# A change to a kernel

A Trainium2 kernel in raw Bass. Each change is traced through the code before it is run; then its result is given, and at the end why.

## The inputs

From the reference program:

~~~python
kernel_name = 'mk_decoder_preln_d2_seqx_r8_1dfb91'
~~~

The reference program's inputs, by name, type and shape:

~~~text
x: float32 [8, 128, 128]
ctx_1024: float32 [8, 128, 128]
mask_Bx1xSxS2_ik1: int32 [8, 1, 128, 128]
L0_attn_W_in: float32 [128, 128]
L0_attn_W_val: float32 [128, 128]
L0_attn_W_q: float32 [128, 128]
L0_attn_W_mix: float32 [4, 128]
L0_attn_W_rout: float32 [128, 128]
L0_attn_W_up: float32 [128, 128]
L0_attn_W_gate: float32 [128, 128]
L0_attn_W_down: float32 [128, 128]
L0_attn_logit_decay: float32 [4, 32]
L0_attn_initial_state: float32 [4, 32]
L0_xattn_Wq: float32 [128, 128]
L0_xattn_bq: float32 [128]
L0_xattn_Wk: float32 [128, 128]
L0_xattn_bk: float32 [128]
L0_xattn_Wv: float32 [128, 128]
L0_xattn_bv: float32 [128]
L0_xattn_Wo: float32 [128, 128]
L0_xattn_bo: float32 [128]
L0_ffn_router_w: float32 [16, 128]
L0_ffn_bias: float32 [16]
L0_ffn_gate_w: float32 [16, 128, 128]
L0_ffn_up_w: float32 [16, 128, 128]
L0_ffn_down_w: float32 [16, 128, 128]
L0_ffn_sh_gate_w: float32 [128, 256]
L0_ffn_sh_up_w: float32 [128, 256]
L0_ffn_sh_down_w: float32 [256, 128]
L1_attn_lt_w_in: float32 [384, 128]
L1_attn_lt_b_in: float32 [384]
L1_attn_lt_w_out: float32 [128, 128]
L1_attn_lt_b_out: float32 [128]
L1_attn_st_w_in: float32 [384, 128]
L1_attn_st_b_in: float32 [384]
L1_attn_st_w_out: float32 [128, 128]
L1_attn_st_b_out: float32 [128]
L1_attn_protos: float32 [8, 128]
L1_attn_fus_w: float32 [128, 256]
L1_attn_fus_b: float32 [128]
L1_ffn_centroids: float32 [8, 128]
L1_ffn_W1: float32 [8, 128, 512]
L1_ffn_b1: float32 [8, 512]
L1_ffn_W2: float32 [8, 512, 128]
L1_ffn_b2: float32 [8, 128]
~~~

## The kernel

This version passes the check below. Parts that the changes do not touch are left out, as marked.

~~~python
from contextlib import ExitStack
import concourse.bass as bass
from concourse import mybir
F32 = mybir.dt.float32
F16 = mybir.dt.float16
BF16 = mybir.dt.bfloat16
I32 = mybir.dt.int32
ALU = mybir.AluOpType
ACT = mybir.ActivationFunctionType
X = mybir.AxisListType.X
B, S, D = 8, 128, 128
H, HD = 16, 8
G, J = 4, 4
SLOT = 32
SPLIT_ROWS = 24
MAX_SCALE = 256.0
BIG = float(2 ** 100)
EPS = 1e-5
NS = 4
E0, E0ALL = 16, 18
E1, FC1 = 8, 4
HALF = 4
SEGS = 8
PAD = 8
SENTINEL, TAKEN = -3e38, 3e38
class Pair:
    def __init__(self, kind, i, n, norm):
        self.kind, self.i, self.n, self.norm = kind, i, n, norm
def one(ap):
    return ap.rearrange("p a n -> p (a n)")
def program(nc, A, out):
    ctx = ExitStack()
    with ctx:
        def sb(name, shape, dt=F32):
            return ctx.enter_context(nc.sbuf_tensor(name, shape, dt))
        def pb(name, cols):
            return ctx.enter_context(nc.psum_tensor(name, [128, cols], F32))
        def sem(name):
            return ctx.enter_context(nc.semaphore(name))
        x_all = sb("x_all", [128, B, D])
        xn = sb("xn", [128, HALF, D])
        xnT_all = sb("xnT_all", [128, B * S])
        xnT = sb("xnT", [128, 2 * S])
        stats = sb("stats", [128, HALF, 6])
        mv = sb("mv", [128, HALF, 2])
        ln_var = sb("ln_var", [128, HALF])
        guess = sb("guess", [128, HALF])
        newton = sb("newton", [128, HALF])
        rstd = sb("rstd", [128, HALF])
        eps = sb("eps", [128, 1])
        ident = sb("ident", [128, 128])
        ident_h = sb("ident_h", [128, 128], F16)
        ident_b = sb("ident_b", [128, 128], BF16)
        ones_f = sb("ones_f", [128, 128])
        ones_h = sb("ones_h", [1, 128], F16)
        rope = sb("rope", [128, 512])
        small = sb("small", [128, 24])
        wa = sb("wa", [128, 7 * D + NS])
        decay_in = sb("decay_in", [128, 2])
        wb = sb("wb", [128, 6 * D])
        wd = sb("wd", [128, 10 * D + SEGS])
        bias_in = sb("bias_in", [1, 2176])
        bias_hi = sb("bias_hi", [1, 2176], F16)
        bias_lo = sb("bias_lo", [1, 2176], F16)
        lt_bo = sb("lt_bo", [128, 1])
        r_w = sb("r_w", [128, E0 + E1])
        r_bias = sb("r_bias", [128, E0])
        b2_sb = sb("b2_sb", [E1, D])
# ... lines 69 to 77 left out
        ctx_tok = sb("ctx_tok", [128, 2, D])
        mask_in = sb("mask_in", [128, 2, S], I32)
        qkv = sb("qkv", [128, 2, 3 * D])
        rope_c = sb("rope_c", [128, 2 * D])
# ... lines 82 to 130 left out
        w0 = sb("w0", [128, 2, 3 * 128])
        silu_h = sb("silu_h", [128, 2, 512])
        gated = sb("gated", [128, 2, 512])
        w1 = sb("w1", [128, 2, 2 * 512 + FC1])
        hid = sb("hid", [128, 2, FC1, 512])
        sc = [pb("sc0", 1024), pb("sc1", 1024)]
        bk4, bk5, bk6, bk7 = (pb(f"bk{n}", 512) for n in (4, 5, 6, 7))
        bk7h = bk7[:, :].bitcast(F16)
        bank_a, bank_b = sc[0][:, 0:512], sc[0][:, 512:1024]
        bank_c, bank_d = sc[1][:, 0:512], sc[1][:, 512:1024]
        AV = bk6[:, 0:H * 17].rearrange("p (h c) -> p h c", c=17)
        ld_x, ld_wa, ld_wb, ld_const, ld_ctx_t, ld_ctx, ld_mask = (
            sem(n) for n in ("ld_x", "ld_wa", "ld_wb", "ld_const", "ld_ctx_t", "ld_ctx", "ld_mask"))
        wait_held = sem("wait_held")
        ld_w0 = [sem("ld_w0a"), sem("ld_w0b")]
        ld_w1 = [sem("ld_w1a"), sem("ld_w1b")]
        stored = sem("stored")
        ready, made = sem("ready"), sem("made")
        ln_step, ln_guess, xn_done, xnT_ps, xnT_sb, x_done, x_end = (
            sem(n) for n in ("ln_step", "ln_guess", "xn_done", "xnT_ps", "xnT_sb", "x_done", "x_end"))
        a_mix_ps, a_mix, a_mixT, a_sub, a_exp, a_proj, a_sig, a_silu, a_upd, a_scan, a_upg, a_qs, a_rs, a_read, a_out = (
            sem("a_" + n) for n in ("mix_ps", "mix", "mixT", "sub", "exp", "proj", "sig", "silu", "upd", "scan",
                                    "upg", "qs", "rs", "read", "out"))
        qk_ps, v_ps, rope_m, rope_rd, qkv_sb, v_sb = (
            sem(n) for n in ("qk_ps", "v_ps", "rope_m", "rope_rd", "qkv_sb", "v_sb"))
        u_hi, u_lo, u_stack_ps, u_qkT, u_s, u_max, u_mhi, u_m, u_qm_ps, u_qmT = (
            sem("u_" + n) for n in ("hi", "lo", "stack_ps", "qkT", "s", "max", "mhi", "m", "qm_ps", "qmT"))
        u_st, u_exp, u_phi_a, u_phi_d, u_plo_d, u_plo_p, u_vhi, u_vlo, u_av, u_rsum, u_norm, u_ao = (
            sem("u_" + n) for n in ("st", "exp", "phi_a", "phi_d", "plo_d", "plo_p", "vhi", "vlo", "av", "rsum",
                                    "norm", "ao"))
        aoT_ps, aoT_sb, o_ps = (sem(n) for n in ("aoT_ps", "aoT_sb", "o_ps"))
        d_seg_ps, d_seg, d_cnt_ps, d_ab, d_segT_ps, d_segT, d_long_ps, d_long, d_short_ps, d_lx, d_short, d_shT_ps, d_shT, e_mask, e_q, e_any = (
            sem(n) for n in ("d_seg_ps", "d_seg", "d_cnt_ps", "d_ab", "d_segT_ps", "d_segT", "d_long_ps", "d_long",
                             "d_short_ps", "d_lx", "d_short", "d_shT_ps", "d_shT", "e_mask", "e_q", "e_any"))
        r_ps, r_low, r_exp, r_step, gT_ps, gT_sb, b2_ps, b2_add = (
            sem(n) for n in ("r_ps", "r_low", "r_exp", "r_step", "gT_ps", "gT_sb", "b2_ps", "b2_add"))
        c_gu, c_silu, c_act, c_y, c_acc = (sem("c_" + n) for n in ("gu", "silu", "act", "y", "acc"))
        f_h, f_gelu, f_y, f_acc = (sem("f_" + n) for n in ("h", "gelu", "y", "acc"))
        XN_B, XN_C, XN_D, XN_F = 8, 16, 24, 40
        XT_B, XT_C, XT_D, XT_F = 2, 6, 8, 12
        LN_B, LN_C, LN_D, LN_F = 2, 6, 8, 16
        UNITS_D = 8
        AO_D = 4
        OUT_B = 4
        OUT_D = 6
        def cross(i):
            return Pair("cross", i, 2 * i, None)
        def long(j):
            first = isinstance(j, int) and j == 0
            return Pair("long", j, UNITS_D if first else UNITS_D - 2 + 6 * j, 0 if first else 2 * j - 1)
        def given(j):
            last = isinstance(j, int) and j == B // 2 - 1
            return Pair("given", j, UNITS_D + 22 if last else UNITS_D + 6 + 6 * j, 7 if last else 2 * j + 2)
        def segment(j):
            first = isinstance(j, int) and j == 0
            return Pair("segment", j, UNITS_D + 2 if first else UNITS_D + 2 + 6 * j, None)
        def parts(p, s):
            if p.kind == "given":
                return xn[:, 2 + s, :], ctx_tok[:, s, :], ctx_tok[:, s, :]
            return qkv[:, s, 0:D], qkv[:, s, D:2 * D], qkv[:, s, 2 * D:]
        def attention_b(engine, stage):
            stage(cross(0), None)
            with engine.Fori(1, B // 2) as i:
                stage(cross(i), cross(i - 1))
            stage(None, cross(B // 2 - 1))
        def attention_de(engine, stage):
            stage(long(0), None)
            stage(segment(0), long(0))
            with engine.Fori(1, B // 2) as j:
                stage(long(j), segment(j - 1))
                stage(given(j - 1), long(j))
                stage(segment(j), given(j - 1))
            last = B // 2 - 1
            stage(None, segment(last))
            stage(given(last), None)
            stage(None, given(last))
        B_QK, B_V, B_O = 0, 512, 640
        B_LT, B_ST, B_STO, B_FUS = 768, 1152, 1536, 1664
        def seq(b):
            return one(x_all[:, bass.ds(b, 1), :]) if not isinstance(b, int) else x_all[:, b, :]
        block = ctx.enter_context(nc.Block())
        @block.sync
        def _(sp):
            sp.dma_start(x_all[:, :, :], A["x"].rearrange("b s d -> s b d")).then_inc(ld_x, 16)
            sp.dma_start(ident[:, :], A["ident"]).then_inc(ld_const, 16)
            sp.dma_start(wa[:, :], A["wa"]).then_inc(ld_wa, 16)
            sp.dma_start(decay_in[:, :], A["decay"]).then_inc(ld_wa, 16)
            sp.dma_start(bias_in[:, :], A["bias"]).then_inc(ld_const, 16)
            sp.dma_start(small[:, :], A["small"]).then_inc(ld_const, 16)
            sp.dma_start(wb[:, :], A["wb"]).then_inc(ld_wb, 16)
            sp.dma_start(rope[:, :], A["rope"]).then_inc(ld_wb, 16)
            sp.dma_start(wd[:, :], A["wd"]).then_inc(ld_wb, 16)
            sp.dma_start(lt_bo[:, :], A["lt_bo"]).then_inc(ld_wb, 16)
            sp.dma_start(r_w[:, :], A["r_w"]).then_inc(ld_wb, 16)
            sp.dma_start(r_bias[:, :], A["r_bias"].partition_broadcast(128)).then_inc(ld_wb, 16)
            sp.dma_start(b2_sb[:, :], A["b2"]).then_inc(ld_wb, 16)
            def load_ctx_t(i):
                sp.dma_start(ctxT[:, :, :], A["ctx_t"][bass.ds(i, 1)].rearrange("a d b s -> (a d) b s")
                             if not isinstance(i, int) else A["ctx_t"][i]).then_inc(ld_ctx_t, 16)
            load_ctx_t(0)
            with sp.Fori(1, B // 2) as i:
                sp.wait_ge(v_ps, 2 * i)
                load_ctx_t(i)
            for e in range(2):
                sp.dma_start(w0[:, e, :], A["w0"][e]).then_inc(ld_w0[e], 16)
            with sp.Fori(1, E0ALL // 2) as p:
                for slot in range(2):
                    sp.wait_ge(c_y, 4 * p - 2 + 2 * slot)
                    sp.dma_start(w0[:, slot, :], A["w0"][bass.ds(2 * p + slot, 1)].rearrange("a d n -> (a d) n"))\
                      .then_inc(ld_w0[slot], 16)
            def load_pair(i):
                pick = (lambda a: a[i]) if isinstance(i, int) else (
                    lambda a: a[bass.ds(i, 1)].rearrange("a d b s -> (a d) b s"))
                sp.dma_start(ctx_tok[:, :, :], pick(A["ctx"])).then_inc(ld_ctx, 16)
                sp.dma_start(mask_in[:, :, :], pick(A["mask"])).then_inc(ld_mask, 16)
            load_pair(0)
            for e in range(2):
                sp.dma_start(w1[:, e, :], A["w1"][e]).then_inc(ld_w1[e], 16)
            with sp.Fori(1, B // 2) as i:
                sp.wait_ge(u_vlo, UNITS_D + 2 + 6 * i)
                load_pair(i)
            with sp.Fori(1, E1 // 2) as p:
                for slot in range(2):
                    sp.wait_ge(f_y, 4 * p - 2 + 2 * slot)
                    sp.dma_start(w1[:, slot, :], A["w1"][bass.ds(2 * p + slot, 1)].rearrange("a d n -> (a d) n"))\
                      .then_inc(ld_w1[slot], 16)
            sp.wait_ge(f_acc, 2 * E1)
            sp.dma_start(out.rearrange("b s d -> s b d"), x_all[:, :, :]).then_inc(stored, 16)
            sp.wait_ge(stored, 16)
        @block.gpsimd
        def _(pool):
            pool.memset(eps[:, :], EPS).then_inc(ready, 1)
            pool.memset(ones_f[:, :], 1.0)
            pool.memset(ones_h[:, :], 1.0)
            pool.memset(q_stack[:, :, :], 0.0)
            pool.memset(k_stack[:, :, :], 0.0).then_inc(ready, 1)
            pool.memset(v_split[:, :, :, 2 * HD:], 1.0)
            pool.memset(ranked[:, :, E0:], SENTINEL)
            pool.memset(ranked1[:, :, E1:], SENTINEL)
            pool.memset(comb[:, E0:, :], 1.0)
            pool.memset(seg_ab[:, :, :, SEGS + 1:], 0.0)
            pool.memset(seg_ab[:, :, 0, SEGS:SEGS + 1], 1.0)
            pool.memset(seg_ab[:, :, 1, SEGS:SEGS + 1], -BIG)
            pool.wait_ge(ready, 2)
            pool.memset(k_stack[:, :, :].rearrange("p s (h c) -> p s h c", c=SLOT)[:, :, :, 24:26], MAX_SCALE)\
                .then_inc(ready, 1)
            heads = lambda a: a.rearrange("p (h c) -> p h c", c=HD)
            def stage(p, q):
                if p:
                    for s in range(2):
                        qq, kk, _ = parts(p, s)
                        qs = q_stack[:, s, :].rearrange("p (h c) -> p h c", c=SLOT)
                        ks = k_stack[:, s, :].rearrange("p (h c) -> p h c", c=SLOT)
                        pool.wait_ge(u_hi, p.n + s + 1)
                        pool.tensor_tensor(qs[:, :, 16:24], heads(qq), qs[:, :, 0:8], ALU.subtract)
                        pool.tensor_tensor(ks[:, :, 8:16], heads(kk), ks[:, :, 0:8], ALU.subtract).then_inc(u_lo, 1)
                if q:
                    for s in range(2):
                        pool.wait_ge(u_phi_d, q.n + s + 1)
                        pool.tensor_tensor(p_lo[:, s, 1, :], probs[:, s, 1, :], p_hi[:, s, 1, :], ALU.subtract)\
                            .then_inc(u_plo_p, 1)
                if p:
                    for s in range(2):
                        _, _, v = parts(p, s)
                        pool.wait_ge(u_vhi, p.n + s + 1)
                        pool.tensor_tensor(v_split[:, s, :, HD:2 * HD], heads(v), v_split[:, s, :, 0:HD],
                                           ALU.subtract).then_inc(u_vlo, 1)
            attention_b(pool, stage)
            attention_de(pool, stage)
        @block.scalar
        def _(act):
            def evac_xT(dst, src, count):
                act.wait_ge(xnT_ps, count)
                act.activation(dst, src, ACT.Copy).then_inc(xnT_sb, 1)
            def rsqrt(group, count):
                act.wait_ge(ln_step, 6 * group + 2)
                act.activation(ln_var[:, 0:count], mv[:, 0:count, 1], ACT.Ln, bias=eps[:, 0:1]).then_inc(ln_guess, 1)
                act.wait_ge(ln_guess, 2 * group + 1)
                act.activation(guess[:, 0:count], ln_var[:, 0:count], ACT.Exp, scale=-0.5).then_inc(ln_guess, 1)
            act.wait_ge(ready, 1)
            rsqrt(0, 4)
            rsqrt(1, 4)
            evac_xT(xnT_all[:, 0:512], bk4[:, :], 1)
            evac_xT(xnT_all[:, 512:1024], bk5[:, :], 2)
            act.wait_ge(a_sub, 1)
            act.activation(mix_e[:, :, :], mix_e[:, :, :], ACT.Exp).then_inc(a_exp, 1)
            act.wait_ge(ld_wa, 32)
            act.activation(decay[:, :], decay_in[:, 0:1], ACT.Sigmoid)
            for h in range(2):
                act.wait_ge(a_proj, h + 1)
                act.activation(wg[:, h * 512:(h + 1) * 512], (bank_a, bank_b)[h], ACT.Sigmoid).then_inc(a_sig, 1)
            for k, (dst, banks) in enumerate(((cand, (bank_c, bank_d)), (local_gate, (bk4[:, :], bk5[:, :])))):
                for h in range(2):
                    act.wait_ge(a_proj, 3 + 2 * k + h)
                    act.activation(dst[:, h * 512:(h + 1) * 512], banks[h], ACT.Silu).then_inc(a_silu, 1)
            for h in range(2):
                act.wait_ge(a_qs, h + 1)
                act.activation(wg[:, h * 512:(h + 1) * 512], wg[:, h * 512:(h + 1) * 512], ACT.Silu)\
                   .then_inc(a_rs, 1)
            def exps(n, s):
                for half in range(2):
                    act.wait_ge(u_st, 2 * n + half + 1)
                    act.activation(probs[:, s, half, :], sc[half][:, :], ACT.Exp, scale=HD ** -0.5).then_inc(u_exp, 1)
            def probs_high(n, s):
                act.wait_ge(u_exp, 2 * n + 1)
                act.activation(p_hi[:, s, 0, :], probs[:, s, 0, :], ACT.Copy).then_inc(u_phi_a, 1)
            def inputs(p):
                for s in range(2):
                    if p.kind == "cross":
                        act.wait_ge(v_ps, p.n + s + 1)
                        act.wait_ge(u_vlo, p.n) if not isinstance(p.n, int) else None
                        act.activation(qkv[:, s, 2 * D:], bk6[:, 384:512], ACT.Copy).then_inc(v_sb, 1)
                    elif p.kind != "given":
                        act.wait_ge(qk_ps, 8 + 4 * p.i + (2 if p.kind == "segment" else 0) + s + 1)
                        act.wait_ge(u_vlo, p.n)
                        act.activation(qkv[:, s, :], bk5[:, 0:384], ACT.Copy).then_inc(qkv_sb, 1)
                if p.kind == "segment":
                    act.wait_ge(d_segT_ps, p.i + 1)
                    act.activation(segT[:, :, :, :].rearrange("p s a t -> p (s a t)"),
                                   bk7h[:, 0:512].bitcast(BF16), ACT.Copy).then_inc(d_segT, 1)
            def stacks(n, s):
                act.wait_ge(u_stack_ps, n + 1)
                act.activation(qkT[:, s, :, :].rearrange("p a b -> p (a b)"), bk7h, ACT.Copy).then_inc(u_qkT, 1)
            def stacks_m(n, s):
                act.wait_ge(u_qm_ps, n + 1)
                act.activation(qmT[:, s, :, :].rearrange("p a b -> p (a b)"), bk7h[:, 0:512], ACT.Copy)\
                   .then_inc(u_qmT, 1)
            def evac_ao(count, kind):
                act.wait_ge(aoT_ps, count + 1)
                act.activation(aoT[:, kind, :, :].rearrange("p s t -> p (s t)"), bk4[:, 256:512], ACT.Copy)\
                   .then_inc(aoT_sb, 1)
            def outputs(q):
                if q.kind == "cross":
                    evac_ao(q.i, 0)
                elif q.kind == "long":
                    evac_ao(AO_D + 2 * q.i, 0)
                elif q.kind == "segment":
                    evac_ao(AO_D + 2 * q.i + 1, 1)
                    for s in range(2):
                        act.wait_ge(d_long_ps, 2 * q.i + s + 1)
                        act.activation(longT[:, s, :], bk5[:, 0:128], ACT.Identity, bias=lt_bo[:, 0:1])\
                           .then_inc(d_long, 1)
                        act.wait_ge(d_shT_ps, 2 * q.i + s + 1)
                        act.activation(shortT[:, s, :], bk5[:, 256:384], ACT.Copy).then_inc(d_shT, 1)
            def stage(p, q):
                if q:
                    exps(q.n, 0)
                if p and p.kind != "segment":
                    rsqrt(LN_B + p.i if p.kind == "cross" else LN_D + p.norm, 2)
                    if p.kind != "given":
                        evac_xT(xnT[:, :], bk4[:, 0:256], (XT_B if p.kind == "cross" else XT_D) + p.i + 1)
                if q:
                    exps(q.n + 1, 1)
                if p:
                    inputs(p)
                for s in range(2):
                    if q:
                        probs_high(q.n + s, s)
                    if p:
                        stacks(p.n + s, s)
                if p:
                    for s in range(2):
                        stacks_m(p.n + s, s)
                if q:
                    outputs(q)
            attention_b(act, stage)
            rsqrt(LN_C, 4)
            rsqrt(LN_C + 1, 4)
            evac_xT(xnT_all[:, 0:512], bk4[:, :], XT_C + 1)
            evac_xT(xnT_all[:, 512:1024], bk5[:, :], XT_C + 2)
            act.wait_ge(r_low, 1)
            act.activation(sg[:, :, :], sg[:, :, :], ACT.Exp, scale=-1.0)\
               .then_inc(r_exp, 1)
            def silu(n, k):
                act.wait_ge(c_gu, n + 1)
                act.activation(silu_h[:, k % 2, :], (bank_a, bank_b)[k % 2], ACT.Silu).then_inc(c_silu, 1)
            silu(0, 0)
            silu(1, 1)
            with act.Fori(0, E0ALL // 2 - 1) as p:
                for k in range(4):
                    silu(4 * p + 2 + k, k)
            for k in range(2):
                silu(2 * E0ALL - 2 + k, k)
            attention_de(act, stage)
            rsqrt(LN_F, 4)
            rsqrt(LN_F + 1, 4)
            evac_xT(xnT_all[:, 0:512], bk4[:, :], XT_F + 1)
            evac_xT(xnT_all[:, 512:1024], bk5[:, :], XT_F + 2)
            act.wait_ge(r_low, 2)
            act.activation(sg[:, :, 0:E1], sg[:, :, 0:E1], ACT.Exp, scale=-1.0)\
               .then_inc(r_exp, 1)
            for h in range(2):
                act.wait_ge(gT_ps, h + 1)
                act.activation(gatesT[:, h * 512:(h + 1) * 512], (bk6, bk7)[h][0:E1, :], ACT.Copy).then_inc(gT_sb, 1)
            def gelu(n, k):
                slot = k // 2
                for fc in range(FC1):
                    act.wait_ge(f_h, 4 * n + fc + 1)
                    act.activation(hid[:, k % 2, fc, :], (bank_a, bank_b, bank_c, bank_d)[fc], ACT.Gelu,
                                   bias=w1[:, slot, 1024 + fc:1025 + fc]).then_inc(f_gelu, 1)
            with act.Fori(0, E1 // 2) as p:
                for k in range(4):
                    gelu(4 * p + k, k)
        @block.tensor
        def _(pe):
            def transposes(dst, first, count, group):
                for k in range(count):
                    pe.wait_ge(xn_done, first + k + 1)
                    mm = pe.transpose(dst[:, k * 128:(k + 1) * 128], xn[:, k, :], ident[:, :])
                mm.then_inc(xnT_ps, 1)
            def add_bias(dst, at, width):
                pe.matmul(dst, ones_h[:, :], bias_hi[:, at:at + width], start=True, stop=True)
                return pe.matmul(dst, ones_h[:, :], bias_lo[:, at:at + width], start=False, stop=True,
                                 skip_group_check=True)
            pe.wait_ge(ld_const, 48)
            transposes(bk4[:, :], 0, 4, 0)
            transposes(bk5[:, :], 4, 4, 1)
            pe.wait_ge(ld_wa, 32)
            W = {name: wa[:, k * D:(k + 1) * D] for k, name in
                 enumerate(("in", "val", "gate", "q", "up", "rout", "down"))}
            for b in range(B):
                if b % HALF == 0:
                    pe.wait_ge(xnT_sb, b // HALF + 1)
                mm = pe.matmul(bk6[:, NS * b:NS * b + NS], xnT_all[:, b * S:(b + 1) * S], wa[:, 7 * D:],
                               start=True, stop=True)
            mm.then_inc(a_mix_ps, 1)
            def project(bank, name, h):
                pe.matmul(bank, W[name], xnT_all[:, h * 512:(h + 1) * 512], start=True, stop=True)\
                  .then_inc(a_proj, 1)
# ... lines 460 to 462 left out
            project(bank_d, "val", 1)
            project(bk4[:, :], "gate", 0)
            project(bk5[:, :], "gate", 1)
            for h in range(2):
# ... lines 467 to 486 left out
            def stack_T(n, s):
                pe.wait_ge(u_lo, n + 1)
                for g in range(G):
                    pe.transpose(bk7h[:, g * 128:(g + 1) * 128], q_stack[:, s, g * 128:(g + 1) * 128], ident_h[:, :])
                for g in range(G):
                    mm = pe.transpose(bk7h[:, 512 + g * 128:640 + g * 128], k_stack[:, s, g * 128:(g + 1) * 128],
                                      ident_h[:, :])
                mm.then_inc(u_stack_ps, 1)
# ... lines 495 to 507 left out
            def heads(s, half, rows, stationary, moving, mask, swap):
                if mask:
                    for jj in range(2):
                        mask_pass(sc[half][:, jj * 512:(jj + 1) * 512], s, mask, swap)
                for g in range(G):
                    for jj in range(2):
                        r = slice(32 * (2 * half + jj), 32 * (2 * half + jj) + rows)
                        mm = pe.matmul(sc[half][:, jj * 512 + g * 128:jj * 512 + (g + 1) * 128],
                                       stationary(r, g), moving(r, g), start=not mask, stop=True,
                                       skip_group_check=bool(mask))
                return mm
            def scores(p, q, s):
                n = p.n + s
                mask = p.kind if p.kind in ("segment", "given") else None
                pe.wait_ge(u_qkT, n + 1)
                for half in range(2):
                    if s == 1:
                        pe.wait_ge(u_max, 2 * n - 1 + half)
                    elif q:
                        pe.wait_ge(u_exp, 2 * q.n + 3 + half)
                    heads(s, half, SPLIT_ROWS, lambda r, g: qkT[r, s, g, :], lambda r, g: qkT[r, s, 4 + g, :],
                          mask, False).then_inc(u_s, 1)
            def stack_maxima(n, s):
                pe.wait_ge(u_m, n + 1)
                if s == 1:
                    pe.wait_ge(u_qmT, n)
                for g in range(G):
                    mm = pe.transpose(bk7h[:, g * 128:(g + 1) * 128], q_stack[:, s, g * 128:(g + 1) * 128],
                                      ident_h[:, :])
                mm.then_inc(u_qm_ps, 1)
            def scores_T(q, s):
                n = q.n + s
                mask = q.kind if q.kind in ("segment", "given") else None
                pe.wait_ge(u_qmT, n + 1)
                for half in range(2):
                    if s == 1:
                        pe.wait_ge(u_exp, 2 * n - 1 + half)
                    heads(s, half, SLOT, lambda r, g: qkT[r, s, 4 + g, :], lambda r, g: qmT[r, s, g, :],
                          mask, True).then_inc(u_st, 1)
# ... lines 547 to 563 left out
            def inputs(p):
                if p.kind == "cross":
                    pe.wait_ge(ld_ctx_t, 16 * p.i + 16)
                    pe.wait_ge(xnT_sb, XT_B + p.i + 1)
                    for s in range(2):
                        if s == 1:
# ... lines 570 to 582 left out
                elif p.kind in ("long", "segment"):
                    at, bias, count = (0, B_LT, 4 * p.i) if p.kind == "long" else (3, B_ST, 4 * p.i + 2)
                    pe.wait_ge(xnT_sb, XT_D + p.i + 1)
                    for s in range(2):
                        if s == 1:
                            pe.wait_ge(qkv_sb, count + s)
                        add_bias(bk5[:, 0:384], bias, 384)
                        pe.matmul(bk5[:, 0:384], xnT[:, s * S:(s + 1) * S], wd[:, at * D:(at + 3) * D],
                                  start=False, stop=True, skip_group_check=True).then_inc(qk_ps, 1)
                    if p.kind == "segment":
# ... lines 593 to 606 left out
                        pe.wait_ge(d_segT, p.i + 1)
                else:
                    pe.wait_ge(e_mask, p.i + 1)
            def outputs(q):
                if q.kind == "given":
                    return
                for s in range(2):
                    pe.wait_ge(u_ao, q.n + s + 1)
                    mm = pe.transpose(bk4[:, 256 + 128 * s:384 + 128 * s], ao[:, s, :], ident[:, :])
                mm.then_inc(aoT_ps, 1)
                if q.kind == "cross":
                    pe.wait_ge(aoT_sb, q.i + 1)
                    for s in range(2):
                        add_bias(bk5[:, 128 * s:128 * s + 128], B_O, 128)
                        mm = pe.matmul(bk5[:, 128 * s:128 * s + 128], aoT[:, 0, s, :], wb[:, 5 * D:], start=False,
                                       stop=True, skip_group_check=True)
                    mm.then_inc(o_ps, 1)
                if q.kind == "segment":
                    pe.wait_ge(aoT_sb, AO_D + 2 * q.i + 2)
                    for s in range(2):
                        c = 2 * q.i + s
                        if s == 1:
                            pe.wait_ge(x_done, OUT_D + c)
                        pe.matmul(bk5[:, 0:128], wd[:, 6 * D:7 * D], aoT[:, 0, s, :], start=True, stop=True)\
                          .then_inc(d_long_ps, 1)
                        add_bias(bk4[:, 0:128], B_STO, 128)
                        pe.matmul(bk4[:, 0:128], aoT[:, 1, s, :], wd[:, 7 * D:8 * D], start=False, stop=True,
                                  skip_group_check=True).then_inc(d_short_ps, 1)
                        pe.wait_ge(d_short, c + 1)
                        pe.wait_ge(d_long, c + 1)
                        pe.transpose(bk5[:, 256:384], short[:, s, :], ident[:, :]).then_inc(d_shT_ps, 1)
                        pe.wait_ge(d_shT, c + 1)
                        add_bias(bk5[:, 128:256], B_FUS, 128)
                        pe.matmul(bk5[:, 128:256], longT[:, s, :], wd[:, 8 * D:9 * D], start=False, stop=False,
                                  skip_group_check=True)
                        pe.matmul(bk5[:, 128:256], shortT[:, s, :], wd[:, 9 * D:10 * D], start=False, stop=True,
                                  skip_group_check=True).then_inc(o_ps, 1)
            def stage(p, q):
                if q:
                    scores_T(q, 0)
                if p and p.kind == "cross":
                    transposes(bk4[:, 0:256], XN_B + p.n, 2, None)
                if p and p.kind == "long":
                    transposes(bk4[:, 0:256], XN_D + 2 * p.norm, 2, None)
                if q:
                    scores_T(q, 1)
                if p:
                    inputs(p)
                    for s in range(2):
                        stack_T(p.n + s, s)
                        scores(p, q, s)
                if q:
                    for s in range(2):
                        values(q.n + s, s)
                if p:
                    for s in range(2):
                        stack_maxima(p.n + s, s)
                if q:
                    outputs(q)
            pe.wait_ge(ready, 3)
            pe.wait_ge(made, 2)
            pe.wait_ge(ld_wb, 7 * 16)
            attention_b(pe, stage)
            transposes(bk4[:, :], XN_C, 4, None)
            transposes(bk5[:, :], XN_C + 4, 4, None)
            for b in range(B):
                if b % HALF == 0:
                    pe.wait_ge(xnT_sb, XT_C + b // HALF + 1)
                mm = pe.matmul(bk6[:, E0 * b:E0 * (b + 1)], xnT_all[:, b * S:(b + 1) * S], r_w[:, 0:E0],
                               start=True, stop=True)
            mm.then_inc(r_ps, 1)
            def gate_up(e, n, k):
                slot, h = k // 2, k % 2
                if h == 0:
                    pe.wait_ge(ld_w0[slot], 16 * e + 16)
                t = xnT_all[:, h * 512:(h + 1) * 512]
                pe.matmul((bank_a, bank_b)[h], w0[:, slot, 0:128], t, start=True, stop=True)
                pe.matmul((bank_c, bank_d)[h], w0[:, slot, 128:256], t, start=True, stop=True).then_inc(c_gu, 1)
            def down(n, k, first):
                slot, h = k // 2, k % 2
                pe.wait_ge(c_act, n + 1)
                if not first:
                    pe.wait_ge(c_acc, n - 1)
                for b in range(HALF):
                    mm = pe.matmul((bk4, bk5)[h][:, b * 128:(b + 1) * 128], gated[:, h, b * 128:(b + 1) * 128],
                                   w0[:, slot, 256:384], start=True, stop=True)
                mm.then_inc(c_y, 1)
# ... lines 694 to 710 left out
            for b in range(B):
                if b % HALF == 0:
                    pe.wait_ge(xnT_sb, XT_F + b // HALF + 1)
                mm = pe.matmul(bk6[:, E1 * b:E1 * (b + 1)], xnT_all[:, b * S:(b + 1) * S], r_w[:, E0:],
                               start=True, stop=True)
            mm.then_inc(r_ps, 1)
            def hidden(e, n, k):
                slot, h = k // 2, k % 2
                if h == 0:
                    pe.wait_ge(ld_w1[slot], 16 * e + 16)
                for fc in range(FC1):
                    if not (isinstance(n, int) and n == 0):
                        pe.wait_ge(f_gelu, 4 * n - 3 + fc)
                    pe.matmul((bank_a, bank_b, bank_c, bank_d)[fc], w1[:, slot, fc * 128:(fc + 1) * 128],
                              xnT_all[:, h * 512:(h + 1) * 512], start=True, stop=True).then_inc(f_h, 1)
            def mixed(n, k, first):
                slot, h = k // 2, k % 2
                pe.wait_ge(f_gelu, 4 * n + 4)
                if not first:
                    pe.wait_ge(f_acc, n - 1)
                for b in range(HALF):
                    for fc in range(FC1):
                        mm = pe.matmul((bk4, bk5)[h][:, b * 128:(b + 1) * 128],
                                       hid[:, h, fc, b * 128:(b + 1) * 128],
                                       w1[:, slot, 512 + fc * 128:512 + (fc + 1) * 128],
                                       start=fc == 0, stop=fc == FC1 - 1)
                mm.then_inc(f_y, 1)
            hidden(0, 0, 0)
            pe.wait_ge(r_step, 2)
            for b in range(B):
                mm = pe.transpose((bk6, bk7)[b // HALF][0:E1, b % HALF * 128:b % HALF * 128 + 128], gates1[:, b, :],
                                  ident[:, :])
                if b % HALF == HALF - 1:
                    mm.then_inc(gT_ps, 1)
            for h in range(2):
                pe.wait_ge(gT_sb, h + 1)
                for b in range(HALF):
                    t = h * 512 + b * 128
                    mm = pe.matmul((bk6, bk7)[h][:, b * 128:(b + 1) * 128], gatesT[:, t:t + 128], b2_sb[:, :],
# ... lines 750 to 752 left out
                hidden((k + 1) // 4, k + 1, (k + 1) % 4)
                mixed(k, k, k < 2)
            with pe.Fori(1, E1 // 2 - 1) as p:
                for k in range(4):
                    hidden(p + (k + 1) // 4, 4 * p + k + 1, (k + 1) % 4)
                    mixed(4 * p + k, k, False)
            last = 2 * E1 - 4
            for k in range(4):
                if k < 3:
                    hidden(E1 // 2 - 1, last + k + 1, k + 1)
                mixed(last + k, k, False)
        @block.vector
        def _(dve):
            def norm(first, count, group, at=0, any_valid=None):
                dve.sem_inc(wait_held, 1)
                for k in range(count):
                    op = dve.bn_stats(stats[:, k, :], seq(first + k))
                op.then_inc(ln_step, 1)
                dve.wait_ge(ln_step, 6 * group + 1)
                dve.sem_inc(wait_held, 1)
                for k in range(count):
                    op = dve.bn_aggr(mv[:, k, :], stats[:, k, :])
                op.then_inc(ln_step, 1)
                var, y, t, scale = mv[:, 0:count, 1], guess[:, 0:count], newton[:, 0:count], rstd
                dve.wait_ge(ln_guess, 2 * group + 2)
                dve.tensor_tensor(t, y, y, ALU.mult).then_inc(ln_step, 1)
                dve.wait_ge(ln_step, 6 * group + 3)
                dve.scalar_tensor_tensor(t, var, EPS, t, ALU.add, ALU.mult).then_inc(ln_step, 1)
                dve.wait_ge(ln_step, 6 * group + 4)
                dve.tensor_scalar(t, t, -0.5, 1.5, ALU.mult, ALU.add).then_inc(ln_step, 1)
                dve.wait_ge(ln_step, 6 * group + 5)
                dve.tensor_tensor(rstd[:, 0:count], y, t, ALU.mult).then_inc(ln_step, 1)
                dve.wait_ge(ln_step, 6 * group + 6)
                if any_valid is not None:
                    dve.tensor_tensor(rstd_any[:, :], rstd[:, 0:2], mask_any[:, :, 1], ALU.mult).then_inc(e_q, 1)
                    dve.wait_ge(e_q, any_valid + 1)
                    scale = rstd_any
                for k in range(count):
                    dve.tensor_scalar(xn[:, at + k, :], seq(first + k), mv[:, k, 0:1], scale[:, k:k + 1],
                                      ALU.subtract, ALU.mult).then_inc(xn_done, 1)
            dve.wait_ge(ld_x, 16)
            norm(0, 4, 0)
            dve.wait_ge(xnT_ps, 1)
            norm(4, 4, 1)
            dve.wait_ge(ld_const, 48)
            dve.tensor_copy(ident_h[:, :], ident[:, :])
            dve.tensor_copy(ident_b[:, :], ident[:, :])
            dve.tensor_copy(bias_hi[:, :], bias_in[:, :]).then_inc(made, 1)
            mix = bk6[:, 0:B * NS].rearrange("p (b n) -> p b n", b=B)
            dve.wait_ge(a_mix_ps, 1)
            steps = [0]
            def step(op):
                steps[0] += 1
                op.then_inc(a_scan, 1)
                dve.wait_ge(a_scan, steps[0])
            step(dve.tensor_reduce(mix_m[:, :], mix, X, ALU.max))
            dve.wait_ge(made, 1)
            dve.tensor_tensor(bias_lo[:, :], bias_in[:, :], bias_hi[:, :], ALU.subtract).then_inc(made, 1)
            dve.tensor_tensor(mix_e[:, :, :], mix, mix_m[:, :].unsqueeze(2).to_broadcast([128, B, NS]), ALU.subtract)\
               .then_inc(a_sub, 1)
            dve.wait_ge(a_exp, 1)
            step(dve.tensor_reduce(mix_m[:, :], mix_e[:, :, :], X, ALU.add))
            step(dve.reciprocal(mix_m[:, :], mix_m[:, :]))
            step(dve.tensor_tensor(mix_e[:, :, :], mix_e[:, :, :], mix_m[:, :].unsqueeze(2).to_broadcast([128, B, NS]),
                                   ALU.mult))
            for b in range(B):
# ... lines 819 to 825 left out
            for b in range(B):
                t = slice(b * S, (b + 1) * S)
                dve.wait_ge(a_upd, b // HALF + 1)
                op = dve.tensor_tensor_scan(states[:, t], decay[:, 0:1].to_broadcast([128, S]), cand[:, t],
                                            decay_in[:, 1:2], ALU.mult, ALU.add)
            step(op)
            for h in range(2):
                t = slice(h * 512, (h + 1) * 512)
# ... lines 834 to 845 left out
            for h in range(2):
                xs = x_all[:, HALF * h:HALF * (h + 1), :].rearrange("p b d -> p (b d)")
                dve.wait_ge(a_out, h + 1)
                dve.tensor_tensor(xs, (bk4, bk5)[h][:, :], xs, ALU.add).then_inc(x_done, 1)
            dve.wait_ge(x_done, 2)
            heads_of = lambda a: a.rearrange("p (h c) -> p h c", c=HD)
            def split_high(p, s):
                q, k, _ = parts(p, s)
                qs = q_stack[:, s, :].rearrange("p (h a c) -> p h a c", a=4, c=HD)
                ks = k_stack[:, s, :].rearrange("p (h a c) -> p h a c", a=4, c=HD)
                twice = lambda a: heads_of(a).unsqueeze(2).to_broadcast([128, H, 2, HD])
                dve.tensor_copy(qs[:, :, 0:2, :], twice(q))
                dve.tensor_copy(ks[:, :, 0:3:2, :], twice(k)).then_inc(u_hi, 1)
# ... lines 859 to 870 left out
            def probs_parts(n, s):
                dve.wait_ge(u_exp, 2 * n + 2)
                dve.tensor_copy(p_hi[:, s, 1, :], probs[:, s, 1, :]).then_inc(u_phi_d, 1)
                dve.wait_ge(u_phi_a, n + 1)
                dve.tensor_tensor(p_lo[:, s, 0, :], probs[:, s, 0, :], p_hi[:, s, 0, :], ALU.subtract)\
                   .then_inc(u_plo_d, 1)
            def normalise(n, s):
                r = rsum[:, s, :]
                dve.wait_ge(u_av, n + 1)
                dve.reciprocal(r, AV[:, :, 2 * HD]).then_inc(u_rsum, 1)
                dve.wait_ge(u_rsum, n + 1)
                wide = r.unsqueeze(2).to_broadcast([128, H, HD])
                dve.tensor_tensor(av_h[:, s, :, :], AV[:, :, 0:HD], wide, ALU.mult)
                dve.tensor_tensor(av_l[:, s, :, :], AV[:, :, HD:2 * HD], wide, ALU.mult).then_inc(u_norm, 1)
                dve.wait_ge(u_norm, n + 1)
                dve.tensor_tensor(heads_of(ao[:, s, :]), av_h[:, s, :, :], av_l[:, s, :, :], ALU.add).then_inc(u_ao, 1)
            def inputs_cross(p):
                for s in range(2):
                    n = p.n + s
                    dve.wait_ge(qk_ps, n + 1)
                    dve.tensor_tensor(rope_c[:, :], bk5[:, 0:256], rope[:, 0:256], ALU.mult)
                    dve.tensor_tensor(rope_s[:, :], bk5[:, 256:512], rope[:, 256:512], ALU.mult).then_inc(rope_rd, 1)
                    dve.wait_ge(rope_rd, n + 1)
                    dve.tensor_tensor(qkv[:, s, 0:2 * D], rope_c[:, :], rope_s[:, :], ALU.add).then_inc(rope_m, 1)
                    dve.wait_ge(rope_m, n + 1)
                    split_high(p, s)
            def inputs_segment(p):
# ... lines 898 to 917 left out
                dve.wait_ge(d_lx, 9 * i + 6)
                dve.tensor_reduce(seg_m[:, :, 2], seg_cnt[:, :, :], X, ALU.add).then_inc(d_lx, 1)
                dve.wait_ge(d_lx, 9 * i + 7)
                dve.tensor_scalar(lone[:, :, 0], seg_m[:, :, 2], 1.0, None, ALU.is_equal)
# ... lines 922 to 939 left out
            def outputs(q):
                if q.kind == "cross":
                    two = bk5[:, 0:256].rearrange("p (s d) -> p s d", s=2)
                    both = x_all[:, bass.ds(2 * q.i, 2), :] if not isinstance(q.i, int) else x_all[:, 2 * q.i:2 * q.i + 2, :]
                    dve.wait_ge(o_ps, q.i + 1)
                    dve.tensor_tensor(both, two, both, ALU.add).then_inc(x_done, 1)
                elif q.kind == "segment":
                    for s in range(2):
                        c = 2 * q.i + s
                        dve.wait_ge(d_short_ps, c + 1)
                        dve.scalar_tensor_tensor(short[:, s, :], bk4[:, 0:128], lone[:, s, 1:2], lone_x[:, s, :],
                                                 ALU.mult, ALU.add).then_inc(d_short, 1)
                        dve.wait_ge(o_ps, OUT_B + c + 1)
                        dve.tensor_tensor(seq(c), bk5[:, 128:256], seq(c), ALU.add).then_inc(x_done, 1)
                    dve.wait_ge(x_done, OUT_D + 2 * q.i + 2)
                elif q.kind == "given":
                    for s in range(2):
                        dve.wait_ge(u_ao, q.n + s + 1)
                        dve.tensor_tensor(seq(2 * q.i + s), ao[:, s, :], seq(2 * q.i + s), ALU.add).then_inc(x_end, 1)
            def stage(p, q):
                if p and p.kind == "cross":
                    norm(p.n, 2, LN_B + p.i)
                if p and p.kind == "long":
                    norm(2 * p.i, 2, LN_D + p.norm)
                if p and p.kind == "given":
                    inputs_given(p)
                    norm(2 * p.i, 2, LN_D + p.norm, at=2, any_valid=p.i)
                    dve.wait_ge(xn_done, XN_D + 2 * p.norm + 2)
                    dve.wait_ge(ld_ctx, 16 * p.i + 16)
                if p and p.kind == "cross":
                    inputs_cross(p)
                elif p:
                    for s in range(2):
                        if p.kind != "given":
                            dve.wait_ge(qkv_sb, 4 * p.i + (2 if p.kind == "segment" else 0) + s + 1)
                        dve.wait_ge(u_qm_ps, p.n)
                        split_high(p, s)
                    if p.kind == "segment":
                        inputs_segment(p)
                for s in range(2):
                    if q:
                        probs_parts(q.n + s, s)
                    if p:
                        maxima(p.n + s, s)
                if q:
                    for s in range(2):
                        normalise(q.n + s, s)
                if p:
                    for s in range(2):
                        _, _, v = parts(p, s)
                        if p.kind == "cross":
                            dve.wait_ge(v_sb, p.n + s + 1)
                        dve.tensor_copy(v_split[:, s, :, 0:HD], heads_of(v)).then_inc(u_vhi, 1)
                if q:
                    outputs(q)
            dve.wait_ge(ready, 3)
            dve.wait_ge(made, 2)
            dve.wait_ge(ld_wb, 7 * 16)
            attention_b(dve, stage)
            dve.wait_ge(x_done, 2 + B // 2)
            norm(0, 4, LN_C)
            dve.wait_ge(xnT_ps, XT_C + 1)
            norm(4, 4, LN_C + 1)
            chain = [0]
            chained = rope_m
            CHAIN0 = 8
            def link(op):
                chain[0] += 1
                op.then_inc(chained, 1)
                dve.wait_ge(chained, CHAIN0 + chain[0])
            def top(k, values, rest, width):
                for b in range(B):
                    op = dve.max(top8[:, b, :], values[:, b, :])
                link(op)
                link(dve.memset(top8[:, :, k:], SENTINEL))
                for b in range(B):
                    op = dve.match_replace(rest[:, b, :], top8[:, b, :], values[:, b, :], TAKEN)
                link(op)
                link(dve.tensor_scalar(picked[:, :, 0:width], rest[:, :, 0:width], TAKEN, None, ALU.is_equal))
# ... lines 1019 to 1063 left out
            def gate(n, k):
                dve.wait_ge(c_silu, n + 1)
                dve.tensor_tensor(gated[:, k % 2, :], (bank_c, bank_d)[k % 2], silu_h[:, k % 2, :], ALU.mult)\
                   .then_inc(c_act, 1)
            def add_experts(y, done, weights, e, n, k, first):
                dve.wait_ge(y, n + 1)
                if not first:
                    dve.wait_ge(done, n - 1)
                for b in range(HALF):
                    bb = HALF * (k % 2) + b
                    w = weights[:, e, bb:bb + 1] if isinstance(e, int) else one(weights[:, bass.ds(e, 1), bb:bb + 1])
                    op = dve.scalar_tensor_tensor(x_all[:, bb, :], (bk4, bk5)[k % 2][:, b * 128:(b + 1) * 128], w,
                                                  x_all[:, bb, :], ALU.mult, ALU.add)
                op.then_inc(done, 1)
# ... lines 1078 to 1092 left out
            attention_de(dve, stage)
            dve.wait_ge(x_end, B)
            norm(0, 4, LN_F)
            dve.wait_ge(xnT_ps, XT_F + 1)
            norm(4, 4, LN_F + 1)
            dve.wait_ge(r_ps, 2)
# ... lines 1099 to 1121 left out
def kernel(**inputs):
# ... lines 1123 to 1126 left out
    T = lambda name: a[name].T
# ... lines 1128 to 1132 left out
    angle = np.arange(S, dtype=np.float32)[:, None] * np.tile(inv.astype(np.float32), 2 * H)[None, :]
# ... lines 1134 to 1140 left out
    arrays = {
# ... lines 1142 to 1146 left out
        "small": np.tile(np.concatenate([np.arange(8, 0, -1), np.tril(np.ones((4, 4)), -1).ravel()])
# ... lines 1148 to 1169 left out
    for name, value in arrays.items():
        value = np.ascontiguousarray(value)
        feed["in_" + name] = value
        args[name] = nc.dram_tensor("in_" + name, value.shape, mybir.dt.from_np(value.dtype), kind="ExternalInput").ap()
    out = nc.dram_tensor("out", (B, S, D), F32, kind="ExternalOutput").ap()
# ... lines 1175 to 1177 left out
~~~

## The check

Each version is built for the chip and then run in the instruction-level simulator with its race detector on. The run must end, and the outputs must be finite and agree with the reference within bounds. A version can fail by a data race, a semaphore race, a deadlock, NaN or inf, wrong values, a read of memory that it has not written, or a refusal by the build. The simulator fills memory that was never written with NaN and refuses most reads of bytes that still belong to an earlier tile. The race detector takes semaphore waits and drains, with what follows from them, as order. Queue order serves between TensorE's matmuls and transposes, except in the row-tile case below; on another engine it does not order a compute instruction's write after an earlier compute instruction's read, whatever the distance. It also counts as data races, when nothing orders them, two engines on one PSUM bank and 32-partition quadrant, reads included; two matmuls from different row tiles of one tiling mode into one bank and quadrant; and two Pool instructions in which different Q7 cores both read or both write the same 16 partitions, the cores being counted from each operand's start partition. A wait on an engine's compute instruction covers its earlier compute instructions. Most reads of SBUF or PSUM bytes last written under another tensor's name are refused, padding included.

## Change 1, to the kernel above

~~~diff
--- before.py
+++ after.py
@@ -16,6 +16,8 @@
 MAX_SCALE = 256.0
 BIG = float(2 ** 100)
 EPS = 1e-5
+RSQRT_BITS = float(0x5F3759DF)
+LN_STEPS = 13
 NS = 4
 E0, E0ALL = 16, 18
 E1, FC1 = 8, 4
@@ -46,8 +48,8 @@
         ln_var = sb("ln_var", [128, HALF])
         guess = sb("guess", [128, HALF])
         newton = sb("newton", [128, HALF])
+        halley = sb("halley", [128, HALF])
         rstd = sb("rstd", [128, HALF])
-        eps = sb("eps", [128, 1])
         ident = sb("ident", [128, 128])
         ident_h = sb("ident_h", [128, 128], F16)
         ident_b = sb("ident_b", [128, 128], BF16)
@@ -146,8 +148,8 @@
         ld_w1 = [sem("ld_w1a"), sem("ld_w1b")]
         stored = sem("stored")
         ready, made = sem("ready"), sem("made")
-        ln_step, ln_guess, xn_done, xnT_ps, xnT_sb, x_done, x_end = (
-            sem(n) for n in ("ln_step", "ln_guess", "xn_done", "xnT_ps", "xnT_sb", "x_done", "x_end"))
+        ln_step, xn_done, xnT_ps, xnT_sb, x_done, x_end = (
+            sem(n) for n in ("ln_step", "xn_done", "xnT_ps", "xnT_sb", "x_done", "x_end"))
         a_mix_ps, a_mix, a_mixT, a_sub, a_exp, a_proj, a_sig, a_silu, a_upd, a_scan, a_upg, a_qs, a_rs, a_read, a_out = (
             sem("a_" + n) for n in ("mix_ps", "mix", "mixT", "sub", "exp", "proj", "sig", "silu", "upd", "scan",
                                     "upg", "qs", "rs", "read", "out"))
@@ -259,8 +261,7 @@
             sp.wait_ge(stored, 16)
         @block.gpsimd
         def _(pool):
-            pool.memset(eps[:, :], EPS).then_inc(ready, 1)
-            pool.memset(ones_f[:, :], 1.0)
+            pool.memset(ones_f[:, :], 1.0).then_inc(ready, 1)
             pool.memset(ones_h[:, :], 1.0)
             pool.memset(q_stack[:, :, :], 0.0)
             pool.memset(k_stack[:, :, :], 0.0).then_inc(ready, 1)
@@ -302,14 +303,6 @@
             def evac_xT(dst, src, count):
                 act.wait_ge(xnT_ps, count)
                 act.activation(dst, src, ACT.Copy).then_inc(xnT_sb, 1)
-            def rsqrt(group, count):
-                act.wait_ge(ln_step, 6 * group + 2)
-                act.activation(ln_var[:, 0:count], mv[:, 0:count, 1], ACT.Ln, bias=eps[:, 0:1]).then_inc(ln_guess, 1)
-                act.wait_ge(ln_guess, 2 * group + 1)
-                act.activation(guess[:, 0:count], ln_var[:, 0:count], ACT.Exp, scale=-0.5).then_inc(ln_guess, 1)
-            act.wait_ge(ready, 1)
-            rsqrt(0, 4)
-            rsqrt(1, 4)
             evac_xT(xnT_all[:, 0:512], bk4[:, :], 1)
             evac_xT(xnT_all[:, 512:1024], bk5[:, :], 2)
             act.wait_ge(a_sub, 1)
@@ -375,10 +368,8 @@
             def stage(p, q):
                 if q:
                     exps(q.n, 0)
-                if p and p.kind != "segment":
-                    rsqrt(LN_B + p.i if p.kind == "cross" else LN_D + p.norm, 2)
-                    if p.kind != "given":
-                        evac_xT(xnT[:, :], bk4[:, 0:256], (XT_B if p.kind == "cross" else XT_D) + p.i + 1)
+                if p and p.kind in ("cross", "long"):
+                    evac_xT(xnT[:, :], bk4[:, 0:256], (XT_B if p.kind == "cross" else XT_D) + p.i + 1)
                 if q:
                     exps(q.n + 1, 1)
                 if p:
@@ -394,8 +385,6 @@
                 if q:
                     outputs(q)
             attention_b(act, stage)
-            rsqrt(LN_C, 4)
-            rsqrt(LN_C + 1, 4)
             evac_xT(xnT_all[:, 0:512], bk4[:, :], XT_C + 1)
             evac_xT(xnT_all[:, 512:1024], bk5[:, :], XT_C + 2)
             act.wait_ge(r_low, 1)
@@ -412,8 +401,6 @@
             for k in range(2):
                 silu(2 * E0ALL - 2 + k, k)
             attention_de(act, stage)
-            rsqrt(LN_F, 4)
-            rsqrt(LN_F + 1, 4)
             evac_xT(xnT_all[:, 0:512], bk4[:, :], XT_F + 1)
             evac_xT(xnT_all[:, 512:1024], bk5[:, :], XT_F + 2)
             act.wait_ge(r_low, 2)
@@ -647,6 +634,8 @@
                 if p and p.kind == "cross":
                     transposes(bk4[:, 0:256], XN_B + p.n, 2, None)
                 if p and p.kind == "long":
+                    if q:
+                        pe.wait_ge(aoT_sb, AO_D + 2 * p.i - 1)
                     transposes(bk4[:, 0:256], XN_D + 2 * p.norm, 2, None)
                 if q:
                     scores_T(q, 1)
@@ -768,21 +757,31 @@
                 for k in range(count):
                     op = dve.bn_stats(stats[:, k, :], seq(first + k))
                 op.then_inc(ln_step, 1)
-                dve.wait_ge(ln_step, 6 * group + 1)
+                dve.wait_ge(ln_step, LN_STEPS * group + 1)
                 dve.sem_inc(wait_held, 1)
                 for k in range(count):
                     op = dve.bn_aggr(mv[:, k, :], stats[:, k, :])
                 op.then_inc(ln_step, 1)
-                var, y, t, scale = mv[:, 0:count, 1], guess[:, 0:count], newton[:, 0:count], rstd
-                dve.wait_ge(ln_guess, 2 * group + 2)
-                dve.tensor_tensor(t, y, y, ALU.mult).then_inc(ln_step, 1)
-                dve.wait_ge(ln_step, 6 * group + 3)
-                dve.scalar_tensor_tensor(t, var, EPS, t, ALU.add, ALU.mult).then_inc(ln_step, 1)
-                dve.wait_ge(ln_step, 6 * group + 4)
-                dve.tensor_scalar(t, t, -0.5, 1.5, ALU.mult, ALU.add).then_inc(ln_step, 1)
-                dve.wait_ge(ln_step, 6 * group + 5)
-                dve.tensor_tensor(rstd[:, 0:count], y, t, ALU.mult).then_inc(ln_step, 1)
-                dve.wait_ge(ln_step, 6 * group + 6)
+                v, y, t, w = ln_var[:, 0:count], guess[:, 0:count], newton[:, 0:count], halley[:, 0:count]
+                scale = rstd
+                taken = [2]
+                def step(op):
+                    taken[0] += 1
+                    op.then_inc(ln_step, 1)
+                    dve.wait_ge(ln_step, LN_STEPS * group + taken[0])
+                dve.wait_ge(ln_step, LN_STEPS * group + 2)
+                step(dve.tensor_scalar(v, mv[:, 0:count, 1], EPS, None, ALU.add))
+                step(dve.tensor_scalar(y.bitcast(I32), v.bitcast(I32), -0.5, RSQRT_BITS, ALU.mult, ALU.add))
+                step(dve.tensor_tensor(t, y, y, ALU.mult))
+                step(dve.tensor_tensor(w, v, t, ALU.mult))
+                step(dve.tensor_scalar(t, w, 0.375, -1.25, ALU.mult, ALU.add))
+                step(dve.tensor_tensor(t, t, w, ALU.mult))
+                step(dve.scalar_tensor_tensor(y, t, 1.875, y, ALU.add, ALU.mult))
+                step(dve.tensor_tensor(t, y, y, ALU.mult))
+                step(dve.tensor_tensor(w, v, t, ALU.mult))
+                step(dve.tensor_scalar(t, w, -0.5, 1.5, ALU.mult, ALU.add))
+                step(dve.tensor_tensor(rstd[:, 0:count], y, t, ALU.mult))
+                assert taken[0] == LN_STEPS
                 if any_valid is not None:
                     dve.tensor_tensor(rstd_any[:, :], rstd[:, 0:2], mask_any[:, :, 1], ALU.mult).then_inc(e_q, 1)
                     dve.wait_ge(e_q, any_valid + 1)
~~~

### Trace

**Step 1. Hunks in order.**
- Constants: `RSQRT_BITS` and `LN_STEPS = 13`.
- Buffers: `halley` [128, 4] fp32 is added and `eps` removed.
- Semaphores: `ln_guess` is dropped.
- Pool: the `eps` memset goes; the `ones_f` memset takes over the first `ready` increment.
- ScalarE: `rsqrt`, `act.wait_ge(ready, 1)` and six call sites go, with their `ln_step`/`ln_guess` waits. The `evac_xT` condition is rewritten.
- TensorE `stage`: for `long` with a `q`, a new wait on `aoT_sb` precedes the write of `bk4[:, 0:256]`.
- VectorE `norm`: 13 steps per group instead of 6, touching `ln_var`, `guess`, `newton`, `halley`, `rstd`.

**Step 2. `ready`.** Increments are now `ones_f` (1), `k_stack` (2) and the `MAX_SCALE` memset (3). Pool waits for 2 before the third, while PE and DVE wait for 3. The total is unchanged. The removed ACT wait guarded `eps`, whose printed reader was the removed `Ln`. `ones_f` completes no later than before.

**Step 3. The counts of `ln_step`.** `bn_stats` gives 1 and `bn_aggr` gives 2. `taken` starts at 2, and the calls to `step` number: v, bits, y², w, t, t·w, y, y², w, t, rstd, which is 11. The sum is 13, so the assert holds.
- Groups 0 and 1 end at 13 and 26. Cross takes groups 2 to 5, and LN_C takes 6 and 7.
- In LN_D = 8, `long(0)` has norm 0, `long(j)` 2j−1 and `given(j-1)` 2j. For j=1: groups 9, 10; j=3: 13, 14. `given(3)` has 7, hence 15.
- LN_F is 16 and 17, ending at 234.

Every group index occurs once, in DVE order, so each threshold such as `LN_STEPS * group + 1` is reached by its own increment alone. Only DVE now waits on and increments this semaphore, and each wait follows its increment at once.

**Step 4. Hazards inside `norm`.** Each `step` waits for its own instruction, so `y`, `t`, `w` and `v` are complete before the next reads or overwrites them. Could `bn_aggr` overwrite `mv` while the previous group's `xn` operations still read it? The wait for `LN_STEPS * group + 1` is on a `bn_stats` issued after those operations, and a wait covers the engine's earlier instructions. The same wait, with the later ones, orders the rewrite of `rstd`. `stats` is rewritten only after the previous `bn_aggr` was waited for. The last `step` makes `rstd` complete before `xn` or `rstd_any` uses it.

**Step 5. The arithmetic.** `y.bitcast(I32)` receives `-0.5 * bits(v) + RSQRT_BITS`. The Trainium skill's VectorE page says integers are converted to fp32 and are exact only below 2^24. Is the rounding harmful? Bits near 1e9 round by about 64 units, roughly 2^-17 relative in the mantissa, far below the guess's own 3.4 percent error.
- The next update is y·(0.375w² − 1.25w + 1.875), the third-order formula with w = v·y². It leaves about 2.5·0.034³ ≈ 1e-4.
- The Newton step y·(1.5 − 0.5w) leaves about 1.5e-8 plus rounding.
- EPS is already in `v`, so adding it only once is right. The result for positive v is finite.

Operands are SBUF, 4-byte and unit step, all starting at partition 0, so no pair starts in different quadrants. `guess`, `newton` and `halley` are each written under their own name before their first read; `v` is written by the first step.

**Step 6. Lost order: the write of `xn` after PE's earlier reads.** DVE formerly went through ACT. What is left?
- Group 1: `dve.wait_ge(xnT_ps, 1)` stands.
- `cross(0)`: DVE passed `a_mix_ps`, issued by PE after both groups of transposes.
- `cross(i)`: DVE passed `qk_ps` for cross(i−1), later on PE than its transposes.
- `long(j)`: `qkv_sb` for the earlier long unit follows `qk_ps`.
- `given` writes `xn[:, 2:4]`. Pool and DVE read the previous ones. For j=1, given(0) has units 14 and 15, and segment(1) waits `u_qm_ps` for 16 before the next given norm. Those transposes follow `u_lo`, so both readers are done.
- LN_C+1 and LN_F+1 keep their `xnT_ps` waits.

**Step 7. Lost order: `bk4` between PE and ACT.** Formerly `xn_done` implied that ACT's preceding `evac_ao` was done.
- Cross: PE itself waits `aoT_sb` in `outputs(cross)`, and `xnT_sb` in `inputs`.
- long(1): the last evacuation is long(0), count AO_D = 4, bringing `aoT_sb` to 5. The new wait is AO_D + 2·1 − 1 = 5.
- long(2): long(1) has count 6 and brings 7; the wait is 7. long(3) needs 9, which long(2) brings.

That ACT work belongs to a preceding stage and needs only PE's `aoT_ps`, issued before, so there is no cycle. `long(0)` has no `q`; earlier ACT reads of `bk4` were waited for through `xnT_sb`.
- XN_C follows the `aoT_sb` wait of cross(3). XN_F follows segment(3), which waits `aoT_sb` 4+6+2 = 12.

DVE's reads of `bk4` precede the new norm on DVE, and `xn_done` covers them.

**Step 8. Lost order elsewhere.** Might `scores` with no `q` meet ACT still reading `sc`? `stage(cross(0), None)` and `stage(long(0), None)` wait `xnT_sb`, incremented by an ACT `evac_xT` after the sigmoid or silu reads. The last `given` follows PE waits on ACT evacuations that come after the exponentials. For `bk5`, PE waits `d_long` and `d_shT`, and DVE reads precede later `xn_done` increments. In `bk7`, `scores_T` waits `u_qmT` before the next `stack_T`.

**Step 9. ACT's own writes.** `xnT` and `xnT_all` are overwritten after `xnT_ps`, a PE transpose later than the matmuls that read the old contents. `qkv` is guarded by the retained `u_vlo`; for long(1) that is 12, after segment(0)'s units 10 and 11. `probs` waits `u_st`. The new condition selects cross and long, exactly the kinds that evacuated before.

**Step 10. Left-out lines.** `inputs_segment`, `maxima`, `values` and part of PE's segment inputs are unseen. Segment stages had no `rsqrt`, so their printed ACT order is unaltered there.

**Step 11. Weighing.** No printed line yields a fault. The riskiest new access is PE's transpose into `bk4[:, 0:256]` for long(1), against ACT's read of `bk4[:, 256:512]`; `pe.wait_ge(aoT_sb, AO_D + 2 * p.i - 1)` closes it at 5. The residual doubt is the integer-viewed scalar operation and the unseen lines. The forecast is a pass.

Verdict before the run: it passes the check (chance of passing: 88 in 100).

### Result

The version passed the check.

## Why change 1 passed

A near version failed with a data race:

~~~text
PsumBankConflict: PSUM bank conflict (core 0): PE WRITE(bk4) and the earlier Activation READ(bk4) both use PSUM bank 4, partitions 0-31, and nothing orders them: the earlier instruction is Activation instruction #128 and engine PE is only synchronized with Activation instructions through #126.
Prior Instruction I-540 : ACT Activation wait:S[aoT_ps]>=5 out=[dt.float32@aoT_set:[[512, 128], [1, 256]]] in=[dt.float32@bk4_set+256:[[512, 128], [1, 256]], 0, 1, 0] func=ActivationFunctionType.Copy  update:S[aoT_sb]++1
[cut]
~~~

From that version to this one:

~~~diff
--- before.py
+++ after.py
@@ -635,4 +635,6 @@
                     transposes(bk4[:, 0:256], XN_B + p.n, 2, None)
                 if p and p.kind == "long":
+                    if q:
+                        pe.wait_ge(aoT_sb, AO_D + 2 * p.i - 1)
                     transposes(bk4[:, 0:256], XN_D + 2 * p.norm, 2, None)
                 if q:
~~~

Removing `rsqrt` takes away an order through ScalarE that nothing else gave. Before the change, `long(j)`'s transposes waited for `xn_done`; the norm behind that waited for `ln_guess`, raised by `rsqrt`. For `long(1)`, `rsqrt` stood on ScalarE after the previous stage's `evac_ao`, so that read of `bk4[:, 256:512]` was finished. With `rsqrt` gone, `long(1)`'s `xn_done` implies nothing about it, and `outputs` for a `long` pair has no `aoT_sb` wait of its own.

The near version lacks only the two added lines. Its message names the read: `aoT_ps` >= 5 is `evac_ao(AO_D + 0, 0)`, the evacuation of `long(0)`, and PE is synchronized only through #126, not #128. #126 is likely unit 10's `stacks_m`, whose `u_qmT` `scores_T(q, 0)` awaits. The PE write is likely `long(1)`'s transposes into `bk4[:, 0:256]`: other columns, same bank.

`pe.wait_ge(aoT_sb, AO_D + 2 * p.i - 1)` gives 5, 7 and 9 for j = 1, 2, 3, just what `long(0)`, `long(1)` and `long(2)` bring. ScalarE needs nothing later from PE, so no cycle arises.

The deciding rule is in the check and the message: two engines on one bank and quadrant need an order, whatever the columns. The Trainium skill's PSUM page says the same of trn2. No chip run is shown.

The trace in hindsight. Step 7 decided it: it named the order lost with `rsqrt` and counted the new wait as 5, 7 and 9, and the near version's message shows that very pair for `long(0)`. Two details are false, neither of which touches the verdict. Step 1 counts six `rsqrt` call sites, but the diff removes seven: two at the start, one in `stage`, two for `LN_C` and two for `LN_F`. Step 5 calls every operand unit step, but `mv[:, 0:count, 1]` steps two elements. Recounted: 2 + 11 steps make 13; the last group ends at 18 × 13 = 234; `segment(1)` starts at unit 16 and `long(1)` at 12; `segment(3)` waits for 12.

Step 9's close for `probs`, "waits `u_st`", is thin: part of that chain runs through `maxima` and `values`, whose bodies are left out. Steps 8 and 10 also lean on unprinted lines. The pass settles these in the simulator, along with step 5's doubt over the scalar operation on an integer view.

To carry over. When a change takes a computation off an engine, list what its semaphore also implied about that engine's earlier instructions. In particular, check reads of a PSUM bank that another engine writes next, even at other columns.
